# A change to a kernel

A Trainium2 kernel in raw Bass. Each change is traced through the code before it is run; then its result is given, and at the end why.

## The inputs

The reference program's inputs, by name, type and shape:

~~~text
x: float32 [4, 512, 512]
ctx_512: float32 [4, 512, 128]
L0_xattn_W0: float32 [8, 128, 64]
L0_xattn_a_self0: float32 [8, 64]
L0_xattn_a_neigh0: float32 [8, 64]
L0_xattn_b0: float32 [8, 64]
L0_xattn_W1: float32 [8, 512, 64]
L0_xattn_a_self1: float32 [8, 64]
L0_xattn_a_neigh1: float32 [8, 64]
L0_xattn_b1: float32 [8, 64]
L0_ffn_gate_w: float32 [8, 512]
L0_ffn_gate_proj: float32 [8, 352, 512]
L0_ffn_up_proj: float32 [8, 352, 512]
L0_ffn_down_proj: float32 [8, 512, 352]
L1_xattn_W_k: float32 [128, 128]
L1_xattn_b_k: float32 [128]
L1_xattn_ln_gamma: float32 [512]
L1_xattn_ln_beta: float32 [512]
L1_ffn_w_gate: float32 [512, 2048]
L1_ffn_w_up: float32 [512, 2048]
L1_ffn_w_down: float32 [2048, 512]
~~~

## The kernel

This version passes the check below. Parts that the changes do not touch are left out, as marked.

~~~python
from contextlib import ExitStack
import concourse.bass as bass
from concourse import mybir
F32 = mybir.dt.float32
F32R = mybir.dt.float32r
BF16 = mybir.dt.bfloat16
I32 = mybir.dt.int32
ALU = mybir.AluOpType
ACT = mybir.ActivationFunctionType
AX = mybir.AxisListType
P = 128
B, N, D = 4, 512, 512
T = B * N // P
TB = N // P
DC = D // P
CTX = 128
H, FO = 8, 64
E, FE = 8, 352
RE = -(-FE // P)
I = 2048
Q, RQ = I // (4 * P), 4
UNITS = Q * B
ORDER = [(b, (q - b) % Q) for b in range(B) for q in range(Q)]
# ... lines 24 to 29 stand in the diff
SLOPE = 0.2
MASK = 1e10
GAP_MIN = 65536.0
BOUND_MAX = 16000.0
LN2 = 0.6931472
EXP_SCALE = 1e-30
REAL = 2 * B * N // P + E - 1
NEXT, MORE = 16, 32
BIG = 65536.0
def load_expert(sp, rt, dram, e, gate_up=True, down=True):
    at = slice(e, e + 1) if isinstance(e, int) else bass.ds(e, 1)
    for d in range(DC if gate_up else 0):
        sp.dma_start(rt["raw_gu"][:, d], dram["moe_gu"][at, :, d].rearrange("o p k f -> (o p) k f")
                     ).then_inc(rt["ld_gu"], 16)
    for r in range(RE if down else 0):
        sp.dma_start(rt["raw_dn"][:, r], dram["moe_dn"][at, :, r].rearrange("o p n -> (o p) n")
                     ).then_inc(rt["ld_dn"], 16)
class Chain:
    def __init__(self, eng, sem):
        self.eng, self.sem, self.n = eng, sem, 0
# ... lines 50 to 57 left out
class Norm:
    def __init__(self, tag, sb, sem, X, ident, negh, banks, buffers=2, order=None, xn=None):
        self.order = order or [t % len(banks) for t in range(T)]
        self.X, self.ident, self.negh, self.banks, self.nb = X, ident, negh, banks, buffers
        self.stats = sb(tag + "stats", [P, TB, 6], F32)
        self.mv = sb(tag + "mean_var", [P, T, 2], F32)
        self.ve = sb(tag + "var_eps", [P, T], F32)
        self.rstd = sb(tag + "rstd", [P, T], F32)
        self.nmean = sb(tag + "minus_mean", [P, T], F32)
        self.xn = sb(tag + "xn", [P, buffers, D], F32) if xn is None else xn
        self.var_ready = sem(tag + "var_ready")
        self.rstd_ready = sem(tag + "rstd_ready")
        self.xn_ready = sem(tag + "xn_ready")
        self.turned = sem(tag + "turned")
        self.hi_done = sem(tag + "hi_done")
        self.lo_done = sem(tag + "lo_done")
# ... lines 74 to 121 left out
        before = [n for n in range(t) if self.order[n] == self.order[t]]
# ... lines 123 to 127 left out
    def act_hi(self, eng, t, hi):
        eng.wait_ge(self.turned, t + 1)
        eng.copy(hi, self.bank(t).rearrange("p (d n) -> p d n", d=DC)).then_inc(self.hi_done, 1)
# ... lines 131 to 134 left out
class Logits:
    XN, BANKS = 8, 3
    def __init__(self, sb, sem, outer, dram, x_t, turn_banks, LG, LT):
        self.dram, self.rt, self.X, self.ident, self.negh = dram, outer["route"], outer["X"], outer["ident"], outer["negh"]
        self.x_t, self.turn_banks, self.LG, self.LT = x_t, turn_banks, LG, LT
        self.gw = sb("gw", [P, DC, E])
        self.lgT = sb("lgT", [E, N])
        self.xn = sb("xn", [P, self.XN, D])
        self.st = sb("row_stats", [P, TB, 6])
        self.mv = sb("mean_var", [P, T, 2])
        self.ve = sb("var_eps", [P, T])
        self.rstd = sb("rstd", [P, T])
        self.nmean = sb("minus_mean", [P, T])
        self.ld_gw, self.var_ready, self.rstd_ready = sem("ld_gw"), sem("var_ready"), sem("rstd_ready")
        self.xn_ready, self.turned = sem("xn_ready"), sem("turned")
        self.x_copied = [sem(f"x_copied{c}") for c in range(B)]
        self.lg_done, self.lgT_done, self.lt_done, self.lg_made = (
            sem(n) for n in ("lg_done", "lgT_done", "lt_done", "lg_made"))
        self.xn_stored = [sem(f"xn_stored{k}") for k in range(self.XN)]
# ... lines 154 to 193 left out
    def turned_tile(self, eng, t):
        c, i = divmod(t, TB)
# ... lines 196 to 200 left out
    def act_copy(self, act, t):
        out, bank = self.turned_tile(act, t)
        act.copy(out, bank).then_inc(self.x_copied[t // TB], 1)
# ... lines 204 to 216 left out
    def act_logits(self, act, c):
# ... lines 218 to 220 left out
        act.copy(self.lgT[:, :], self.LG[0:E, :]).then_inc(self.lgT_done, 1)
# ... lines 222 to 233 left out
class Rank:
    J, HALF, CONST = 2 * T, T, 9
    def __init__(self, sb, sem, outer, lo, count_bank, idx_bank, tab_bank, got, index_ready, off_space, blk_space):
# ... lines 237 to 287 left out
        self.got, self.index_ready = got, index_ready
# ... lines 289 to 428 left out
    def pool_gather(self, pool):
        self.lo.wait_stored(pool)
        pool.wait_ge(self.token_made, 1)
        gather_rows(pool, self.rt, self.ident, 0, 0, self.got[0], self.index_ready)
def gather_rows(pool, rt, ident, g, b, got, index_ready):
# ... lines 434 to 437 left out
    pool.indirect_dma_start(out=rt["rows"][:, b, :], out_offset=None, in_=rt["xn_dram"],
                            in_offset=bass.IndirectOffsetOnAxis(ap=rt["index"][b][:, 0:1], axis=0)).then_inc(got, 16)
def route_again(nc, outer, dram):
    with ExitStack() as ctx:
        sems = []
        def sb(name, shape, dt=F32):
            return ctx.enter_context(nc.sbuf_tensor("rl_" + name, shape, dt))
        def sem(name):
            sems.append(nc.alloc_semaphore(name="rl_" + name))
            return sems[-1]
# ... lines 448 to 454 left out
        with nc.Block() as block:
            @block.sync
            def _(sp):
# ... lines 458 to 461 left out
            def _(pool):
# ... lines 463 to 465 left out
                pool.wait_ge(rt["got"][0], 16)
                rank.pool_gather(pool)
                pool.wait_ge(rank.got[0], 16)
            @block.tensor
            def _(pe):
# ... lines 471 to 478 left out
            def _(act):
# ... lines 480 to 487 left out
            def _(dve):
# ... lines 489 to 499 left out
def gat_rows(nc, outer, dram):
    X, ident, negh, flag = outer["X"], outer["ident"], outer["negh"], outer["flag"]
    with ExitStack() as ctx:
        def sb(name, shape, dt=F32):
            return ctx.enter_context(nc.sbuf_tensor("g_" + name, shape, dt))
        sems = []
        def sem(name):
            sems.append(nc.alloc_semaphore(name="ga_" + name))
            return sems[-1]
# ... lines 509 to 514 left out
        w_hi = sb("w_hi", [P, 1 + DC, D], F32R)
        w_lo = sb("w_lo", [P, 1 + DC, D], F32R)
# ... lines 517 to 552 left out
        rank = Rank(sb, sem, outer, lo, HBANK[3], HBANK[0], HBANK[1], outer["route"]["got"],
# ... lines 554 to 575 left out
        with nc.Block() as block:
            @block.sync
            def _(sp):
# ... lines 579 to 617 left out
            def _(pool):
# ... lines 619 to 659 left out
            def _(pe):
                def hidden(b, fc):
# ... lines 662 to 669 left out
                    product3(pe, HBANK[j % 4], w_hi[:, 0, s], w_lo[:, 0, s], c_hi[:, b, :], c_lo[:, b, :], True,
                             True).then_inc(h_done, 1)
                def features(b, m):
# ... lines 673 to 681 left out
                    for d in range(DC):
# ... lines 683 to 686 left out
                        ins = product3(pe, bank, h_hi[:, b % 2, d, s], h_lo[:, b % 2, d, s], w_hi[:, 1 + d, :],
                                       w_lo[:, 1 + d, :], False, d == DC - 1)
# ... lines 689 to 723 left out
            def _(act):
                def ctx_hi(b):
                    act.wait_ge(ld_c[b], 16)
                    act.copy(c_hi[:, b, :], c_raw[:, b, :]).then_inc(c_hi_done, 1)
# ... lines 728 to 734 left out
                def hidden_hi(j):
                    b, fc = divmod(j, DC)
# ... lines 737 to 739 left out
                    act.copy(h_hi[:, b % 2, fc, :], hbuf[:, j % 3, :]).then_inc(h_hi_done, 1)
# ... lines 741 to 752 left out
                def w1_hi(d):
                    act.copy(w_hi[:, 1 + d, :], w_raw[:, 1 + d, :]).then_inc(w_hi_done, 1)
                act.wait_ge(ld_w0, 16)
                act.copy(w_hi[:, 0, :], w_raw[:, 0, :]).then_inc(w_hi_done, 1)
                ctx_hi(0)
                act.wait_ge(first_made, 2)
                act.copy(first[:, :], first_raw[:, :]).then_inc(first_ready, 1)
# ... lines 760 to 771 left out
                act.copy(b1_hi[:, :], b1_row[:, :]).then_inc(b1_hi_done, 1)
# ... lines 773 to 815 left out
            def _(dve):
# ... lines 817 to 850 left out
                def hidden_lo(j):
                    b, fc = divmod(j, DC)
# ... lines 853 to 867 left out
                def w1_lo(d):
                    dve.wait_ge(w_hi_done, d + 2)
                    dve.tensor_tensor(w_lo[:, 1 + d, :], w_raw[:, 1 + d, :], w_hi[:, 1 + d, :].bitcast(F32),
# ... lines 871 to 873 left out
                dve.tensor_tensor(w_lo[:, 0, :], w_raw[:, 0, :], w_hi[:, 0, :].bitcast(F32),
# ... lines 875 to 976 left out
class LoopChain:
    def __init__(self, eng, sem, per, turn):
        self.eng, self.sem, self.per, self.turn, self.n = eng, sem, per, turn, 0
# ... lines 980 to 985 left out
def gat_general(nc, outer, dram):
    X, ident, negh, ps = (outer[k] for k in ("X", "ident", "negh", "ps"))
    with ExitStack() as ctx:
        def sb(name, shape, dt=F32):
            return ctx.enter_context(nc.sbuf_tensor("gg_" + name, shape, dt))
        sems = []
        def sem(name):
            sems.append(nc.alloc_semaphore(name="gg_" + name))
            return sems[-1]
# ... lines 995 to 1025 left out
        with nc.Block() as block:
            @block.sync
            def _(sp):
# ... lines 1029 to 1038 left out
            def _(pool):
# ... lines 1040 to 1048 left out
            def _(pe):
# ... lines 1050 to 1085 left out
            def _(act):
# ... lines 1087 to 1097 left out
            def _(dve):
# ... lines 1099 to 1158 left out
                                lc.end()
                            lc = LoopChain(dve, q["chain_z"], 3 if layer == 0 else 4, t)
                            lc.link(dve.tensor_tensor(z[:, :], z[:, :], bias[:, layer, :], ALU.add))
                            dve.tensor_scalar(ez[:, :], z[:, :], 0.0, None, ALU.min).then_inc(q["z_ready"], 1)
                            dve.wait_ge(q["ez_ready"], t + 1)
                            lc.link(dve.tensor_scalar(ez[:, :], ez[:, :], -1.0, None, ALU.add))
                            if layer == 0:
                                dve.scalar_tensor_tensor(out=z[:, :], in0=z[:, :], scalar=0.0, in1=ez[:, :],
                                                         op0=ALU.max, op1=ALU.add).then_inc(q["y_ready"], 1)
                                dve.wait_ge(q["y_turned"], t + 1)
                                lc.link(dve.tensor_copy(hT[:, :, bass.ds(t * P, P)],
                                                        ps[:, 5, :].rearrange("p (m n) -> p m n", m=DC)))
                            else:
                                lc.link(dve.scalar_tensor_tensor(out=z[:, :], in0=z[:, :], scalar=0.0, in1=ez[:, :],
                                                                 op0=ALU.max, op1=ALU.add))
                                lc.link(dve.tensor_tensor(X[:, bass.ds(t, 1), :], X[:, bass.ds(t, 1), :], z[:, :], ALU.add))
                            lc.end()
        nc.clear_and_free_semaphores(sems)
# ... lines 1177 to 1189 stand in the diff
        self.silu, self.hid_made = sem(tag + "silu"), sem(tag + "hid_made")
        self.hid_hi_done, self.hid_lo_done = sem(tag + "hid_hi_done"), sem(tag + "hid_lo_done")
        self.acc_done, self.acc_free = sem(tag + "acc_done"), sem(tag + "acc_free")
    def gate_bank(self, n, r):
        return self.GU[2 * (RQ * n + r) % 3]
    def up_bank(self, n, r):
        return self.GU[(2 * (RQ * n + r) + 1) % 3]
    @staticmethod
    def down_at(n):
        return 0 if n == UNITS - 1 and FIRST[SPLIT[n]] == n else 2
    def acc(self, n, i):
        return self.ACC[(TB * n + i) % 3]
    def load_gate_up(self, sp, src, s, r):
        if RQ * s + r >= self.SLOTS:
            sp.wait_ge(self.gate_up_lo, RQ * s + r - self.SLOTS + 1)
        k = r % self.SLOTS
        sp.dma_start(self.raw_gu[:, k, :, :], src[RQ * QUARTER[s] + r]).then_inc(self.ld_gu[k], 16)
    def load_down(self, sp, src, s, r):
        if RQ * s + r >= self.SLOTS:
# ... lines 1209 to 1241 stand in the diff
                pe.wait_ge((self.silu, self.hid_made)[m % 2], m // 2 + 1)
            for d in range(DC):
                w = slice(P * d, P * d + P)
                ins = product3(pe, bank, self.w_hi[r][:, j, w], self.w_lo[r][:, j, w], x_hi[:, d, :], x_lo[:, d, :],
# ... lines 1246 to 1253 stand in the diff
            at = slice(P * i, P * i + P)
            for r in range(RQ):
                ins = product3(pe, self.acc(n, i), self.hid_hi[:, r, at], self.hid_lo[:, r, at], self.w_hi[r][:, k, :],
                               self.w_lo[r][:, k, :], r == 0, r == RQ - 1)
            ins.then_inc(self.acc_done, 1)
    def act_silu(self, act, n, r, sg):
        k = RQ * n + r
        act.wait_ge(self.gates, k + 1)
        if k >= 2:
            act.wait_ge(self.hid_made, k - 1)
        act.activation(sg[:, k % 2, :], self.gate_bank(n, r), ACT.Silu).then_inc(self.silu, 1)
    def dve_hid(self, dve, n, r, sg, out):
        k = RQ * n + r
        dve.wait_ge(self.silu, k + 1)
        dve.wait_ge(self.products, k + 1)
        dve.tensor_tensor(out, sg[:, k % 2, :], self.up_bank(n, r), ALU.mult).then_inc(self.hid_made, 1)
def moe(nc, outer, dram):
    X, ident, ps, sem, rt = (outer[k] for k in ("X", "ident", "ps", "sem", "route"))
    FP = RE * P
    kd = outer["kv"]
    with ExitStack() as ctx:
        def sb(name, shape, dt=F32):
            return ctx.enter_context(nc.sbuf_tensor("m_" + name, shape, dt))
        rows, got = rt["rows"], rt["got"]
# ... lines 1278 to 1313 left out
        with nc.Block() as block:
            @block.sync
            def _(sp):
                def reload(e1):
                    sp.wait_ge(gu_lo, e1 + 1)
                    load_expert(sp, rt, dram, e1 + 1, down=False)
                    sp.wait_ge(dn_lo, e1 + 1)
                    load_expert(sp, rt, dram, e1 + 1, gate_up=False)
# ... lines 1322 to 1330 left out
                load_expert(sp, rt, dram, 1, down=False)
                sp.wait_ge(dn_lo, 1)
                load_expert(sp, rt, dram, 1, gate_up=False)
# ... lines 1334 to 1343 left out
            def _(pool):
                def split_down(e1, at):
                    pool.wait_ge(dn_hi, e1 + 1)
                    pool.tensor_tensor(rt["dn_w_lo"][:, at], rt["raw_dn"], rt["dn_w_hi"][:, at].bitcast(F32),
                                       ALU.subtract).then_inc(dn_lo, 1)
                def body(g, j, i):
                    if not isinstance(g, int):
                        pool.wait_ge(x_turned, g)
                        gather_rows(pool, rt, ident, g + 3, j % 4, got[j % 4], rt["index_ready"])
# ... lines 1353 to 1355 left out
                for g in range(1, 4):
                    gather_rows(pool, rt, ident, g, g, got[g], rt["index_ready"])
                split_down(1, slice(1, 2))
                pipeline(pool, body)
                pool.wait_ge(got[REAL % 4], 16 * (REAL // 4 + 1))
# ... lines 1361 to 1363 left out
            def _(pe):
                def turn_rows(b, loads):
                    pe.wait_ge(got[b], 16 * loads)
# ... lines 1367 to 1380 left out
                def down(g, k, entry):
                    w = bass.ds((entry + 1) & 1, 1)
                    pe.wait_ge(h_lo_done, g + 1)
                    pe.wait_ge(y_done, g + 1)
                    pe.wait_ge(dn_lo, number(entry))
                    for r in range(RE):
                        ins = product3(pe, ACC[k], hT_hi[:, k, r, :], hT_lo[:, k, r, :], rt["dn_w_hi"][:, w, r, :],
                                       rt["dn_w_lo"][:, w, r, :], r == 0, r == RE - 1)
                    ins.then_inc(down_done, 1)
                entries = {}
                def body(g, j, i):
# ... lines 1392 to 1405 left out
                    down(g - 1, 1 - k, last)
# ... lines 1407 to 1414 left out
                down(REAL - 1, 0, entries["last"])
            @block.scalar
            def _(act):
# ... lines 1418 to 1420 left out
                def hidden_hi(g, k):
                    act.wait_ge(h_turned, g + 1)
                    act.copy(hT_hi[:, k, :, :], HB.rearrange("p (r n) -> p r n", r=RE)).then_inc(h_hi_done, 1)
                def rows_hi(g, k):
                    act.wait_ge(x_turned, g + 1)
                    act.copy(xT_hi[:, k, :, :], XB.rearrange("p (d n) -> p d n", d=DC)).then_inc(x_hi_done, 1)
                def result(g, k, stores):
                    act.wait_ge(down_done, g + 1)
                    act.wait_ge(stored[k], 16 * stores)
                    act.copy(y[:, k, :], ACC[k]).then_inc(y_done, 1)
                def split(e1, at, ds):
                    act.wait_ge(ld_gu, 16 * DC * e1 + 16 * DC)
                    for d in ds:
                        act.copy(rt["gu_w_hi"][:, at, d], rt["raw_gu"][:, d].unsqueeze(1)).then_inc(gu_hi, 1)
# ... lines 1435 to 1450 left out
                act.copy(rt["dn_w_hi"][:, 0], rt["raw_dn"]).then_inc(dn_hi, 1)
# ... lines 1452 to 1457 left out
                for name in ("wk", "c"):
                    act.copy(kd[name + "_hi"][:, :], kd[name + "_raw"][:, :]).then_inc(kd["hi"], 1)
                result(REAL - 1, 0, (REAL - 1) // 2 + 1)
            @block.vector
            def _(dve):
# ... lines 1463 to 1480 left out
                def split_down(e1, at):
                    dve.wait_ge(ld_dn, 16 * RE * e1 + 16 * RE)
                    dve.tensor_copy(rt["dn_w_hi"][:, at], rt["raw_dn"].unsqueeze(1)).then_inc(dn_hi, 1)
# ... lines 1484 to 1499 left out
                dve.tensor_tensor(rt["dn_w_lo"][:, 0], rt["raw_dn"], rt["dn_w_hi"][:, 0].bitcast(F32),
# ... lines 1501 to 1511 left out
def image_attention(nc, outer, dram):
    X, ident, negh, ps, sem, rt = (outer[k] for k in ("X", "ident", "negh", "ps", "sem", "route"))
    with ExitStack() as ctx:
        def sb(name, shape, dt=F32):
            return ctx.enter_context(nc.sbuf_tensor("a_" + name, shape, dt))
        fxn = sb("pair", [P, TB, D])
        pair = [rt["rows"][:, k, :] for k in range(TB)] + [fxn[:, k, :] for k in range(TB)]
        x_hi = sb("x_hi", [P, DC, N], F32R)
        x_lo = sb("x_lo", [P, DC, N], F32R)
# ... lines 1521 to 1545 left out
        u = outer["units"]
        fx_hi, fx_lo = u.x_hi[0], u.x_lo[0]
# ... lines 1548 to 1564 left out
        with nc.Block() as block:
            @block.sync
            def _(sp):
# ... lines 1568 to 1575 left out
            def _(pool):
# ... lines 1577 to 1596 left out
                u.pool_gate_up(pool, 0, 0)
                frstd_of(1)
                u.pool_gate_up(pool, 0, 1)
            @block.tensor
            def _(pe):
# ... lines 1602 to 1616 left out
                for j in range(TB):
                    s = slice(N + CTX * j, N + CTX * j + CTX)
                    ins = product3(pe, OB, first_hi[:, s], first_lo[:, s], x_hi[:, j, :], x_lo[:, j, :], j == 0, j == TB - 1)
# ... lines 1620 to 1636 left out
            def _(act):
                for b in range(B):
                    hi, _ = key(b)
                    act.wait_ge(kvT_made, b + 1)
                    act.copy(hi[:, 0:N], kvT[:, :]).then_inc(kvT_hi_done, 1)
                    act.wait_ge(kv_turned, b + 1)
                    act.copy(hi[:, N:2 * N], KTB).then_inc(kv_hi_done, 1)
                for i in (0, 2):
                    for t in (i, i + 1):
                        norm.act_norm(act, t)
                    for t in (i, i + 1):
                        norm.act_hi(act, t, x_hi[:, :, P * t:P * t + P])
                act.wait_ge(o_done, 1)
                act.copy(o_hi[:, :], OB).then_inc(o_hi_done, 1)
# ... lines 1651 to 1656 left out
                def fhi_of(t):
                    act.wait_ge(fturned, t + 1)
                    act.copy(fx_hi[:, :, P * t:P * t + P], FX[t % 2].rearrange("p (d n) -> p d n", d=DC)
# ... lines 1660 to 1669 left out
            def _(dve):
# ... lines 1671 to 1741 left out
                for i in range(TB):
                    s = slice(P * i, P * i + P)
                    norm.dve_lo(dve, i, x_hi[:, :, s], x_lo[:, :, s])
# ... lines 1745 to 1765 left out
class Later:
    HALVES, HN = 6, N // 2
    def __init__(self, sb, outer):
        self.X, self.ident, self.negh, self.rt = (outer[k] for k in ("X", "ident", "negh", "route"))
        self.keys, self.u, sem = outer["keys"], outer["units"], outer["sem"]
        self.AT = [outer["ps"][:, 6 + i, :] for i in range(2)]
        self.xn = self.rt["rows"][:, 2:4, :]
        self.y = outer["kv"]["c_raw"][:, 2 * N:4 * N].rearrange("p (i n) -> p i n", i=2)
        M = 2 * self.HALVES
        self.o_hi, self.o_lo = (sb("l_" + n, [P, self.HN], F32R) for n in ("o_hi", "o_lo"))
        self.nmean, self.ve, self.rstd = (sb("l_" + n, [P, 2, M]) for n in ("nmean", "var_eps", "rstd"))
        self.stats = sb("l_stats", [P, 2, 2, 6])
        self.mv = sb("l_mean_var", [P, 2, M, 2])
        self.st = sb("l_st", [P, 2, 6])
        self.smv = sb("l_smv", [P, M, 2])
        self.sve, self.rs, self.nmax, self.den, self.rden = (sb("l_" + n, [P, M]) for n in
                                                             ("sve", "rs", "nmax", "den", "rden"))
        self.got = [sem(f"l_got{i}") for i in range(2)]
        self.added = sem("l_added")
        self.var_ready, self.rstd_ready, self.xn_ready, self.turned, self.hi_done, self.lo_done = (
            [sem(f"l_{n}{k}") for k in range(2)] for n in ("var", "rstd", "xn", "turned", "hi", "lo"))
        self.o_done, self.o_hi_done, self.o_lo_done = sem("l_o_done"), sem("l_o_hi_done"), sem("l_o_lo_done")
        self.sim_done, self.sim_free, self.svar_ready, self.rs_ready = (
            sem("l_" + n) for n in ("sim_done", "sim_free", "svar_ready", "rs_ready"))
        self.y_ready, self.prob_ready, self.x_added = sem("l_y_ready"), sem("l_prob_ready"), sem("l_x_added")
        self.chain_sem = sem("l_chain")
    def link_by(self, chain):
        self.link = chain.link
    def halves(self, h):
        cols = slice(self.HN * (h % 2), self.HN * (h % 2) + self.HN)
        b = 1 + h // 2
        fed = self.u.x_hi[b % 2][:, :, cols], self.u.x_lo[b % 2][:, :, cols]
# ... lines 1798 to 1805 left out
    def fetch(self, pool, h, k):
        for i in range(2):
            if k == 1:
                pool.wait_ge(self.added, 4 * h + i + 1)
            elif h >= 1:
                pool.wait_ge(self.turned[0], 2 * h)
            j = 2 * (TB + 2 * h + i) + k
            pool.indirect_dma_start(out=self.xn[:, i, :], out_offset=None, in_=self.rt["y_dram"],
                                    in_offset=bass.IndirectOffsetOnAxis(ap=self.rt["slot"][:, j:j + 1], axis=0)
                                    ).then_inc(self.got[i], 16)
# ... lines 1816 to 1827 left out
    def pe_turn(self, pe, k, h):
        for i in range(2):
# ... lines 1830 to 1833 left out
            elif h >= 1:
# ... lines 1835 to 1838 left out
    def pe_context(self, pe, h):
        (x_hi, x_lo), _ = self.halves(h)
        pe.wait_ge(self.lo_done[0], 2 * h + 2)
        for j in range(TB):
            s = slice(N + CTX * j, N + CTX * j + CTX)
            ins = product3(pe, self.AT[0][:, 0:self.HN], self.keys["hi"][:, h // 2, s], self.keys["lo"][:, h // 2, s],
                           x_hi[:, j, :], x_lo[:, j, :], j == 0, j == TB - 1)
# ... lines 1846 to 1858 left out
    def act_hi(self, act, k, h):
        hi = self.halves(h)[k][0]
        for i in range(2):
            act.wait_ge(self.turned[k], 2 * h + i + 1)
            act.copy(hi[:, :, P * i:P * i + P], self.four(self.AT[i])).then_inc(self.hi_done[k], 1)
    def act_o_hi(self, act, h):
        act.wait_ge(self.o_done, h + 1)
        act.copy(self.o_hi[:, :], self.AT[0][:, 0:self.HN]).then_inc(self.o_hi_done, 1)
# ... lines 1867 to 1872 left out
    def dve_add(self, dve, h, k):
        for i in range(2):
            t = TB + 2 * h + i
            dve.wait_ge(self.got[i], 16 * (2 * h + k + 1))
# ... lines 1877 to 1933 left out
def later_plan():
    plan = {}
    for h in range(Later.HALVES):
        a, c = 12 * h, 12 * h + 6
        steps = {"fetch0": a - 5, "add0": a - 4, "add1": a, "norm0": a + 1, "turn0": a + 3, "context": a + 4,
                 "similar": a + 5, "centre": c, "scores": c + 1, "exp": c + 2, "prob": c + 2, "norm1": c + 3,
                 "turn1": c + 5}
        if h == 0:
            steps.update(fetch0=None, add0=None, add1=1, norm0=2, context=6, similar=7, centre=7, scores=7)
        for name, slot in steps.items():
            plan.setdefault((name, slot), []).append(h)
    return plan
def ffn(nc, outer, dram, out):
    X, ps, sem, rt = (outer[k] for k in ("X", "ps", "sem", "route"))
    HN = N // 2
    with ExitStack() as ctx:
        def sb(name, shape, dt=F32):
            return ctx.enter_context(nc.sbuf_tensor("f_" + name, shape, dt))
        u, later = outer["units"], outer["later"]
# ... lines 1953 to 1960 stand in the diff
        hid = sb("hid", [P, RQ, N])
        mag = outer["kv"]["c_raw"][:, 0:2 * N].rearrange("p (r n) -> p r n", r=RQ)
        spare = outer["raw"][:, 6 * D:6 * D + 5 * HN].bitcast(BF16).rearrange("p (k n) -> p k n", k=10)
# ... lines 1964 to 2008 stand in the diff
                    sp.dma_start(out[B - 1][:, i:i + 1, :], X[:, t:t + 1, :]).then_inc(stored, 16)
                sp.wait_ge(stored, 16 * (B - 1 + TB))
            @block.gpsimd
            def _(pool):
                def slot_work(slot):
                    for h in due("centre", slot):
                        later.pool_rs(pool, h)
                    for h in due("add1", slot):
                        later.pool_rstd(pool, 0, h)
                    for h in due("prob", slot):
                        later.pool_rstd(pool, 1, h)
                    for h in due("fetch0", slot):
                        later.fetch(pool, h, 0)
                    for h in due("add0", slot):
                        later.fetch(pool, h, 1)
                for r in range(2, RQ):
                    u.pool_gate_up(pool, 0, r)
                    slot_work(r - 1)
                slot_work(RQ - 1)
# ... lines 2028 to 2056 stand in the diff
                    for h in due("turn0", slot):
                        later.pe_turn(pe, 0, h)
                    for h in due("context", slot):
                        later.pe_context(pe, h)
                    for h in due("similar", slot):
                        later.pe_similar(pe, h)
                    for h in due("turn1", slot):
                        later.pe_turn(pe, 1, h)
                for r in range(1, RQ):
                    slot_work(r)
                    u.pe_gate_up(pe, 0, r)
                for n in range(1, UNITS):
                    for r in range(RQ):
                        slot_work(6 * n + r)
                        if r == 0 and n % Q == 0:
                            pe.wait_ge(later.lo_done[1], TB * (n // Q))
                        u.pe_gate_up(pe, n, r)
                    slot_work(6 * n + 4)
                    pe.wait_ge(u.hid_lo_done, RQ * n)
                    u.pe_down(pe, n - 1, (0, 1))
                    slot_work(6 * n + 5)
                    u.pe_down(pe, n - 1, (2, 3))
                for k in range(2):
                    pe.wait_ge(u.hid_lo_done, RQ * LAST + k + 1)
                    u.pe_down(pe, LAST, (2 * k, 2 * k + 1))
            @block.scalar
            def _(act):
# ... lines 2084 to 2100 left out
                        act.wait_ge(mag_free, 2 * n + k)
                    act.activation(mag[:, :, :], hid[:, :, HN * k:HN * k + HN], ACT.Abs).then_inc(mag_ready, 1)
                def round_hid(n):
                    act.wait_ge(masked, 2 * n + 2)
                    if n >= 1:
                        act.wait_ge(u.acc_done, TB * n)
                    for r in range(RQ):
                        act.copy(hid_hi[:, r, :], hid[:, r, :]).then_inc(u.hid_hi_done, 1)
                for r in range(1, RQ):
                    if r >= 2:
                        u.act_gate_up(act, 0, r)
                    early(r)
                    u.act_silu(act, 0, r - 1, sg)
                    late(r)
                for r in range(RQ - 1):
                    u.act_gate_up(act, 1, r)
                u.act_silu(act, 0, RQ - 1, sg)
                size(0, 0)
# ... lines 2119 to 2126 stand in the diff
                        if r == 0:
                            round_hid(n - 1)
                        for s in gate:
                            if r >= 1:
                                u.act_gate_up(act, s, r - 1)
                        for s in down:
# ... lines 2133 to 2144 stand in the diff
                    size(n, 1)
                    early(6 * n + 5)
                for k in range(2):
                    half = slice(HN * k, HN * k + HN)
                    act.wait_ge(masked, 2 * LAST + k + 1)
                    act.wait_ge(u.acc_done, TB * (LAST - 1) + 2 * k + 2)
                    act.copy(hid_hi[:, :, half], hid[:, :, half]).then_inc(u.hid_hi_done, 1)
            @block.vector
            def _(dve):
                chain = Chain(dve, dve_chain)
                link = chain.link
                later.link_by(chain)
                def pre(slot):
                    for h in due("turn0", slot):
                        later.dve_lo(dve, 0, h)
                    for h in due("context", slot):
                        later.dve_o_lo(dve, h)
                    for h in due("turn1", slot):
# ... lines 2163 to 2212 left out
                def evac(n, *tiles):
                    for i in tiles:
                        t = TB * ORDER[n][0] + i
                        dve.wait_ge(u.acc_done, TB * n + i + 1)
# ... lines 2217 to 2224 left out
                for n in range(1, UNITS):
# ... lines 2226 to 2234 left out
                        post(6 * n + r)
                    evac(n - 1, 0)
                    pre(6 * n + 4)
                    keep_two(n, 0)
                    pre(6 * n + 5)
                    evac(n - 1, 1, 2)
                    if n == LAST:
                        split_half(n, 0)
                    keep_two(n, 1)
                    if n == LAST:
                        split_half(n, 1)
                    evac(n - 1, 3)
                evac(LAST, 0, 1, 2, 3)
def build(nc, dram, out):
    with ExitStack() as ctx:
        def sem(name):
            return ctx.enter_context(nc.semaphore(name))
        def sb(name, shape, dt=F32):
# ... lines 2253 to 2258 stand in the diff
            "flag": sb("flag", [1, 1], I32),
            "ps": ctx.enter_context(nc.psum_tensor("ps", [P, 8, 512], F32)),
            "ld_gu": [sem(f"ld_gate_up{r}") for r in range(2)],
            "ld_dn": [sem(f"ld_down{r}") for r in range(RQ)],
            "pool_const": sem("pool_const"),
        }
        raw = sb("raw", [P, (2 * DC * FE) + RE * D])
        gu, dn = 2 * DC * FE, RE * D
        outer["raw"] = raw
        outer["raw_gu"] = raw[:, 0:4 * D].rearrange("p (s k n) -> p s k n", s=2, k=2)
        outer["raw_dn"] = raw[:, 4 * D:6 * D].rearrange("p (s n) -> p s n", s=2)
        route_ = outer["route"] = {
            "raw_gu": raw[:, 0:gu].rearrange("p (d k f) -> p d k f", d=DC, k=2),
            "raw_dn": raw[:, gu:gu + dn].rearrange("p (r n) -> p r n", r=RE),
            "slot": sb("slot", [P, 2 * T], I32),
            "weight": sb("weight", [P, T, 2]),
            "token": sb("token", [P, REAL + 1], I32),
            "table": sb("table", [1, REAL], I32),
# ... lines 2277 to 2280 left out
            "got": [sem(f"e_got{k}") for k in range(4)],
            "index_ready": sem("e_index_ready"),
            "xn_dram": nc.dram_tensor("xn_scratch", (B * N, D), F32, kind="Internal").ap(),
            "y_dram": nc.dram_tensor("y_scratch", (REAL * P, D), F32, kind="Internal").ap(),
            **{k: sem("e_" + k) for k in ("ld_gu", "ld_dn", "gu_hi", "dn_hi")},
        }
        outer["gat_rows"] = [nc.dram_tensor(f"gat_rows{b}", (N, D), F32, kind="Internal").ap() for b in range(B)]
        outer["gat_arg"] = [nc.dram_tensor(f"gat_arg{b}", (N, 1), I32, kind="Internal").ap() for b in range(B)]
# ... lines 2289 to 2291 left out
            gat_general(nc, outer, dram)
            route_again(nc, outer, dram)
        with ExitStack() as kv_inputs, ExitStack() as experts:
            kv = outer["kv"] = {"loaded": sem("kv_loaded"), "hi": sem("kv_hi")}
            for name, shape, dt in (("c_raw", [P, B * N], F32), ("c_hi", [P, B * N], F32R), ("c_lo", [P, B * N], F32R),
                                    ("wk_raw", [P, CTX], F32), ("wk_hi", [P, CTX], F32R), ("wk_lo", [P, CTX], F32R),
                                    ("bk", [P, 1], F32)):
                kv[name] = kv_inputs.enter_context(nc.sbuf_tensor("kv_" + name, shape, dt))
            for name, shape in (("gu_w", [P, 2, DC, 2, FE]), ("dn_w", [P, 2, RE, D])):
                for part in ("_hi", "_lo"):
                    route_[name + part] = experts.enter_context(nc.sbuf_tensor(name + part, shape, F32R))
            moe(nc, outer, dram)
            experts.close()
            with ExitStack() as last:
                def sb_last(name, shape, dt=F32):
                    return last.enter_context(nc.sbuf_tensor(name, shape, dt))
                outer["keys"] = {
                    **{name: sb_last("k_" + name, [P, B - 1, 2 * N], F32R) for name in ("hi", "lo")},
# ... lines 2310 to 2317 stand in the diff
def kernel(x, ctx_512, L0_xattn_W0, L0_xattn_a_self0, L0_xattn_a_neigh0, L0_xattn_b0, L0_xattn_W1,
           L0_xattn_a_self1, L0_xattn_a_neigh1, L0_xattn_b1, L0_ffn_gate_w, L0_ffn_gate_proj, L0_ffn_up_proj,
           L0_ffn_down_proj, L1_xattn_W_k, L1_xattn_b_k, L1_xattn_ln_gamma, L1_xattn_ln_beta, L1_ffn_w_gate,
           L1_ffn_w_up, L1_ffn_w_down):
    import numpy as np
    from concourse import bacc
    from concourse.bass_utils import run_bass_kernel_spmd
    def heads(w):
        return w.transpose(1, 0, 2).reshape(-1, P, H * FO).transpose(1, 0, 2)
    pad = ((0, 0), (0, RE * P - FE), (0, 0))
    def expert_in(w):
        return w.reshape(E, FE, DC, P).transpose(0, 3, 2, 1)
    def quartet_in(w):
        return w.reshape(DC, P, Q, P, RQ).transpose(2, 4, 1, 0, 3).reshape(Q * RQ, P, D)
    a = {k: np.asarray(v) for k, v in locals().items() if hasattr(v, "shape")}
    arrays = {
        "x": a["x"].reshape(B, TB, P, D).transpose(0, 2, 1, 3),
# ... lines 2335 to 2349 left out
        "ffn_dn": a["L1_ffn_w_down"].reshape(Q, P, RQ, D).transpose(0, 2, 1, 3).reshape(Q * RQ, P, D),
# ... lines 2351 to 2353 left out
    for name, v in arrays.items():
        in_map["in_" + name] = np.ascontiguousarray(v)
        dram[name] = nc.dram_tensor("in_" + name, v.shape, mybir.dt.from_np(v.dtype), kind="ExternalInput").ap()
    out = nc.dram_tensor("out", (B, P, TB, D), F32, kind="ExternalOutput").ap()
# ... lines 2358 to 2360 left out
~~~

## The check

Each version is built for the chip and then run in the instruction-level simulator with its race detector on. The run must end, and the outputs must be finite and agree with the reference within bounds. A version can fail by a data race, a semaphore race, a deadlock, NaN or inf, wrong values, a read of memory that it has not written, or a refusal by the build. The simulator fills memory that was never written with NaN and refuses most reads of bytes that still belong to an earlier tile.

## Change 1, to the kernel above

~~~diff
--- before.py
+++ after.py
@@ -24,6 +24,7 @@
 SPLIT = [sum(ORDER[k][1] != ORDER[k - 1][1] for k in range(1, n + 1)) for n in range(UNITS)]
 FIRST = [SPLIT.index(s) for s in range(SPLIT[-1] + 1)]
 QUARTER = [ORDER[n][1] for n in FIRST]
+KEPT = Q
 EPS = 1e-5
 EPS_ATT = 1e-6
 SCALE = float(D) ** -0.5
@@ -1177,13 +1178,18 @@
         nc.all_engine_barrier()
 class Units:
     SLOTS = 2
-    def __init__(self, tag, outer, w_hi, w_lo, x_hi, x_lo):
+    def __init__(self, tag, outer, w, x_hi, x_lo):
         ps = outer["ps"]
-        self.w_hi, self.w_lo, self.x_hi, self.x_lo = w_hi, w_lo, x_hi, x_lo
+        self.w, self.w_hi, self.w_lo, self.x_hi, self.x_lo = [], [], [], x_hi, x_lo
+        for t in w:
+            self.add_weights(t)
         self.raw_gu, self.raw_dn, self.ld_gu, self.ld_dn = (outer[k] for k in ("raw_gu", "raw_dn", "ld_gu", "ld_dn"))
         self.GU = [ps[:, k, :] for k in range(3)]
         self.ACC = [ps[:, 3 + k, :] for k in range(3)]
         sem = outer["sem"]
+        self.store = outer["nc"].dram_tensor("w_scratch", (Q * RQ, P, 2, 3, D), F32, kind="Internal").ap()
+        self.kept_gu, self.kept_dn, self.got_gu, self.got_dn, self.got_last = (
+            [sem(f"{tag}{name}{r}") for r in range(RQ)] for name in ("kept_gu", "kept_dn", "got_gu", "got_dn", "got_last"))
         self.gate_up_hi, self.gate_up_lo = sem(tag + "gate_up_hi"), sem(tag + "gate_up_lo")
         self.down_hi, self.down_lo = sem(tag + "down_hi"), sem(tag + "down_lo")
         self.gates, self.products = sem(tag + "gates"), sem(tag + "products")
@@ -1209,33 +1215,60 @@
             sp.wait_ge(self.down_lo, RQ * s + r - self.SLOTS + 1)
         k = r % self.SLOTS
         sp.dma_start(self.raw_dn[:, k, :], src[RQ * QUARTER[s] + r]).then_inc(self.ld_dn[k], 16)
+    def add_weights(self, t):
+        self.w.append(t)
+        self.w_hi.append(t[:, 0])
+        self.w_lo.append(t[:, 1])
+    def keep_gate_up(self, sp, s, r):
+        sp.wait_ge(self.gate_up_lo, RQ * s + r + 1)
+        sp.dma_start(self.store[RQ * QUARTER[s] + r, :, :, 0:2, :], self.w[r][:, :, 0:2, :].bitcast(F32)
+                     ).then_inc(self.kept_gu[r], 16)
+    def keep_down(self, sp, s, r):
+        sp.wait_ge(self.down_lo, RQ * s + r + 1)
+        sp.dma_start(self.store[RQ * QUARTER[s] + r, :, :, 2, :], self.w[r][:, :, 2, :].bitcast(F32)
+                     ).then_inc(self.kept_dn[r], 16)
+    def fetch_gate_up(self, pool, s, r):
+        pool.wait_ge(self.kept_gu[r], 16 * KEPT)
+        pool.wait_ge(self.products, RQ * (FIRST[s] - 1) + r + 1)
+        pool.dma_start(self.w[r][:, :, 0:2, :], self.store[RQ * QUARTER[s] + r, :, :, 0:2, :]).then_inc(self.got_gu[r], 16)
+    def fetch_down(self, pool, s, r):
+        k = self.down_at(FIRST[s])
+        pool.wait_ge(self.kept_dn[r], 16 * KEPT)
+        got = self.got_dn if k == 2 else self.got_last
+        if k == 2:
+            pool.wait_ge(self.acc_done, TB * FIRST[s])
+        else:
+            pool.wait_ge(self.products, RQ * FIRST[s] + r + 1)
+        pool.dma_start(self.w[r][:, :, k, :], self.store[RQ * QUARTER[s] + r, :, :, 2, :]).then_inc(got[r], 16)
     def loads(self, s, r):
         return 16 * (RQ // self.SLOTS * s + r // self.SLOTS + 1)
     def act_gate_up(self, act, s, r):
         act.wait_ge(self.ld_gu[r % self.SLOTS], self.loads(s, r))
         if s >= 1:
+            act.wait_ge(self.kept_gu[r], 16 * s)
             act.wait_ge(self.products, RQ * (FIRST[s] - 1) + r + 1)
         act.copy(self.w_hi[r][:, 0:2, :], self.raw_gu[:, r % self.SLOTS, :, :]).then_inc(self.gate_up_hi, 1)
     def act_down(self, act, s, r):
         act.wait_ge(self.ld_dn[r % self.SLOTS], self.loads(s, r))
-        if FIRST[s] == UNITS - 1:
-            act.wait_ge(self.products, RQ * FIRST[s] + r + 1)
-        elif s >= 1:
+        if s >= 1:
+            act.wait_ge(self.kept_dn[r], 16 * s)
             act.wait_ge(self.acc_done, TB * FIRST[s])
-        act.copy(self.w_hi[r][:, self.down_at(FIRST[s]), :], self.raw_dn[:, r % self.SLOTS, :]).then_inc(self.down_hi, 1)
+        act.copy(self.w_hi[r][:, 2, :], self.raw_dn[:, r % self.SLOTS, :]).then_inc(self.down_hi, 1)
     def pool_gate_up(self, pool, s, r):
         pool.wait_ge(self.gate_up_hi, RQ * s + r + 1)
         pool.tensor_tensor(self.w_lo[r][:, 0:2, :], self.raw_gu[:, r % self.SLOTS, :, :],
                            self.w_hi[r][:, 0:2, :].bitcast(F32), ALU.subtract).then_inc(self.gate_up_lo, 1)
     def pool_down(self, pool, s, r):
         pool.wait_ge(self.down_hi, RQ * s + r + 1)
-        k = self.down_at(FIRST[s])
-        pool.tensor_tensor(self.w_lo[r][:, k, :], self.raw_dn[:, r % self.SLOTS, :], self.w_hi[r][:, k, :].bitcast(F32),
+        pool.tensor_tensor(self.w_lo[r][:, 2, :], self.raw_dn[:, r % self.SLOTS, :], self.w_hi[r][:, 2, :].bitcast(F32),
                            ALU.subtract).then_inc(self.down_lo, 1)
     def pe_gate_up(self, pe, n, r):
         c = ORDER[n][0] % 2
         x_hi, x_lo = self.x_hi[c], self.x_lo[c]
-        pe.wait_ge(self.gate_up_lo, RQ * SPLIT[n] + r + 1)
+        if SPLIT[n] < KEPT:
+            pe.wait_ge(self.gate_up_lo, RQ * SPLIT[n] + r + 1)
+        else:
+            pe.wait_ge(self.got_gu[r], 16 * (SPLIT[n] - KEPT + 1))
         for j, bank in ((0, self.gate_bank(n, r)), (1, self.up_bank(n, r))):
             m = 2 * (RQ * n + r) + j - 3
             if m >= 0:
@@ -1246,8 +1279,15 @@
                                d == 0, d == DC - 1)
             ins.then_inc((self.gates, self.products)[j], 1)
     def pe_down(self, pe, n, tiles):
-        pe.wait_ge(self.down_lo, RQ * (SPLIT[n] + 1))
         k = self.down_at(n)
+        if SPLIT[n] < KEPT:
+            pe.wait_ge(self.down_lo, RQ * (SPLIT[n] + 1))
+        else:
+            for r in range(RQ):
+                if k == 2:
+                    pe.wait_ge(self.got_dn[r], 16 * (SPLIT[n] - KEPT + 1))
+                else:
+                    pe.wait_ge(self.got_last[r], 16)
         for i in tiles:
             if TB * n + i >= 3:
                 pe.wait_ge(self.acc_free, TB * n + i - 2)
@@ -1953,8 +1993,7 @@
         u.x_hi.append(sb("x_hi1", [P, DC, N], F32R))
         u.x_lo.append(sb("x_lo1", [P, DC, N], F32R))
         for r in range(2, RQ):
-            u.w_hi.append(sb(f"w_hi{r}", [P, 3, D], F32R))
-            u.w_lo.append(sb(f"w_lo{r}", [P, 3, D], F32R))
+            u.add_weights(sb(f"w{r}", [P, 2, 3, D], F32R))
         hid_hi, hid_lo = (outer["kv"][name][:, :].rearrange("p (r n) -> p r n", r=RQ) for name in ("c_hi", "c_lo"))
         u.hid_hi, u.hid_lo = hid_hi, hid_lo
         sg = rt["rows"][:, 0:2, :]
@@ -1964,45 +2003,48 @@
         beats, tally = spare[:, 0:6, :], spare[:, 6:10, :]
         mag_ready, mag_free, masked, dve_chain = sem("f_mag_ready"), sem("f_mag_free"), sem("f_masked"), sem("f_dve_chain")
         stored = sem("f_stored")
-        S, LAST = len(QUARTER), UNITS - 1
+        LAST = UNITS - 1
         plan = later_plan()
         def due(name, slot):
             return plan.get((name, slot), ())
         def starts(n):
             return n < UNITS and FIRST[SPLIT[n]] == n
+        def made(n):
+            s = (SPLIT[n],) if starts(n) else ()
+            return (s, ()) if n < UNITS and SPLIT[n] < KEPT else ((), s)
         with nc.Block() as block:
             @block.sync
             def _(sp):
                 def gate_up(s, r):
-                    if s < S:
+                    if s < KEPT:
                         u.load_gate_up(sp, dram["ffn_gu"], s, r)
                 def down(s, r):
-                    if s < S:
+                    if s < KEPT:
                         u.load_down(sp, dram["ffn_dn"], s, r)
-                gate_up(0, 2)
-                gate_up(0, 3)
-                gate_up(1, 0)
-                gate_up(1, 1)
+                def gate_up_round(s):
+                    for r in range(RQ):
+                        t, k = divmod(RQ * s + r + u.SLOTS, RQ)
+                        gate_up(t, k)
+                        u.keep_gate_up(sp, s, r)
+                def down_round(s):
+                    for r in range(RQ):
+                        t, k = divmod(RQ * s + r + u.SLOTS, RQ)
+                        down(t, k)
+                        u.keep_down(sp, s, r)
+                gate_up_round(0)
                 for n in range(UNITS):
                     if n >= 1 and starts(n - 1):
                         s = SPLIT[n - 1]
-                        down(s, 2)
-                        down(s, 3)
-                        down(s + 1, 0)
-                        down(s + 1, 1)
+                        if s < KEPT:
+                            down_round(s)
                     if starts(n + 1):
                         s = SPLIT[n + 1]
-                        gate_up(s, 2)
-                        gate_up(s, 3)
-                        gate_up(s + 1, 0)
-                        gate_up(s + 1, 1)
+                        if s < KEPT:
+                            gate_up_round(s)
                     if n % Q == 1 and n > Q:
                         c = n // Q - 1
                         sp.wait_ge(u.acc_free, TB * Q * (c + 1))
                         sp.dma_start(out[c], X[:, TB * c:TB * c + TB, :]).then_inc(stored, 16)
-                if starts(LAST):
-                    down(SPLIT[LAST], 2)
-                    down(SPLIT[LAST], 3)
                 for i in range(TB):
                     t = TB * (B - 1) + i
                     sp.wait_ge(u.acc_free, TB * LAST + i + 1)
@@ -2028,29 +2070,28 @@
                 for r in range(RQ):
                     u.pool_gate_up(pool, 1, r)
                 for n in range(1, UNITS):
-                    down = (SPLIT[n - 1],) if starts(n - 1) else ()
-                    gate = (SPLIT[n + 1],) if starts(n + 1) else ()
+                    down, down_new = made(n - 1)
+                    gate, gate_new = made(n + 1)
                     for s in down:
                         u.pool_down(pool, s, 0)
                         u.pool_down(pool, s, 1)
+                    for s in down_new:
+                        for r in range(RQ):
+                            u.fetch_down(pool, s, r)
                     slot_work(6 * n)
                     for s in down:
                         u.pool_down(pool, s, 2)
                         u.pool_down(pool, s, 3)
-                    for s in gate:
-                        u.pool_gate_up(pool, s, 0)
-                    slot_work(6 * n + 1)
-                    for s in gate:
-                        u.pool_gate_up(pool, s, 1)
-                    slot_work(6 * n + 2)
-                    for s in gate:
-                        u.pool_gate_up(pool, s, 2)
-                    slot_work(6 * n + 3)
-                    for s in gate:
-                        u.pool_gate_up(pool, s, 3)
-                if starts(LAST):
                     for r in range(RQ):
-                        u.pool_down(pool, SPLIT[LAST], r)
+                        for s in gate:
+                            u.pool_gate_up(pool, s, r)
+                        for s in gate_new:
+                            u.fetch_gate_up(pool, s, r)
+                        if r < RQ - 1:
+                            slot_work(6 * n + r + 1)
+                for s in made(LAST)[1]:
+                    for r in range(RQ):
+                        u.fetch_down(pool, s, r)
             @block.tensor
             def _(pe):
                 def slot_work(slot):
@@ -2119,8 +2160,7 @@
                 u.act_gate_up(act, 1, RQ - 1)
                 size(0, 1)
                 for n in range(1, UNITS):
-                    down = (SPLIT[n - 1],) if starts(n - 1) else ()
-                    gate = (SPLIT[n + 1],) if starts(n + 1) else ()
+                    (down, _), (gate, _) = made(n - 1), made(n + 1)
                     for r in range(RQ):
                         early(6 * n + r)
                         u.act_silu(act, n, r, sg)
@@ -2133,12 +2173,8 @@
                             if r < 2:
                                 u.act_down(act, s, 2 * r)
                                 u.act_down(act, s, 2 * r + 1)
-                        if n == LAST and starts(n) and r >= 1:
-                            u.act_down(act, SPLIT[n], r - 1)
                         late(6 * n + r)
                     early(6 * n + 4)
-                    if n == LAST and starts(n):
-                        u.act_down(act, SPLIT[n], RQ - 1)
                     size(n, 0)
                     for s in gate:
                         u.act_gate_up(act, s, RQ - 1)
@@ -2253,6 +2289,7 @@
             return ctx.enter_context(nc.sbuf_tensor(name, shape, dt))
         outer = {
             "sem": sem,
+            "nc": nc,
             "X": sb("x", [P, T, D]),
             "ident": sb("ident", [P, P]),
             "negh": sb("minus_half", [P, TB]),
@@ -2310,8 +2347,8 @@
                     **{name: sb_last("k_" + name, [P, N]) for name in ("gamma", "beta")},
                 }
                 x_hi, x_lo = ([sb_last(f"f_{name}0", [P, DC, N], F32R)] for name in ("x_hi", "x_lo"))
-                w_hi, w_lo = ([sb_last(f"f_{name}{r}", [P, 3, D], F32R) for r in range(2)] for name in ("w_hi", "w_lo"))
-                outer["units"] = Units("f_", outer, w_hi, w_lo, x_hi, x_lo)
+                w = [sb_last(f"f_w{r}", [P, 2, 3, D], F32R) for r in range(2)]
+                outer["units"] = Units("f_", outer, w, x_hi, x_lo)
                 outer["later"] = Later(sb_last, outer)
                 image_attention(nc, outer, dram)
                 ffn(nc, outer, dram, out)
~~~

### Trace

**Step 1. The hunks in order.**
- `KEPT = Q`: new constant, 4.
- `Units.__init__`: `w_hi[r]`, `w_lo[r]` become views `t[:, 0]`, `t[:, 1]` of one `[P, 2, 3, D]` tile. New DRAM `w_scratch` and 20 semaphores `kept_gu/kept_dn/got_gu/got_dn/got_last`.
- New `keep_*` (SP stores w to DRAM) and `fetch_*` (Pool loads it back). `act_gate_up`/`act_down` gain `kept` waits. `act_down`/`pool_down` write plane 2 only.
- `pe_gate_up`, `pe_down`: wait on `got_*` from split 4 on.
- `ffn`: `add_weights` for r = 2, 3; `made(n)`; SP rounds; Pool, ACT loops rebuilt; the LAST special cases of SP and ACT removed.
- `build`: `"nc"` entry, `w` allocation.

**Step 2. The schedule in numbers.** Q = 4, RQ = 4, UNITS = 16, TB = 4. The quarters are 0,1,2,3 | 3,0,1,2 | 2,3,0,1 | 1,2,3,0. SPLIT is 0,1,2,3,3,4,5,6,6,7,8,9,9,10,11,12. FIRST is 0,1,2,3,5,6,7,9,10,11,13,14,15 and QUARTER is 0,1,2,3,0,1,2,3,0,1,2,3,0. Splits 0 to 3 cover each quarter once, so `store[RQ * QUARTER[s] + r]` is written once per index, 16 indices in all. Splits 4 to 12 read only indices that were written.

**Step 3. Shapes and legality.** `w[r][:, :, 0:2, :]` is [P,2,2,D] and so is `store[..., 0:2, :]`; plane 2 is [P,2,D] on both sides. Partition is dim 0. The store goes F32 to F32 through `bitcast(F32)`, so SP makes no cast. The fetch goes from F32 to an F32R destination, which the Trainium skill's DMA page calls a cast, allowed only from GpSimd; `pool.dma_start` is that. Both parts were written as F32R outputs, so casting them again should not alter them. A fetch has about 256 runs of at most 4 KiB, far from a descriptor limit.

**Step 4. Space and semaphores.** A tile of 2·3·512·4 bytes equals the former two tiles of 3·512·4 each. SBUF does not grow. Twenty semaphores are added to a total that cannot be formed from the printed lines.

**Step 5. Do the loads keep their order?** `gate_up_round(0)`: divmod(r + 2, 4) gives (0,2),(0,3),(1,0),(1,1), the old set. The load of (0,2) waits `gate_up_lo` ≥ 1 and `keep(0,0)` waits 1; the last pair waits 4 and 4. Round 3 yields t = 3, 3, 4, 4, and `if s < KEPT` drops t = 4. The first loads, (0,0) and (0,1), are in left-out lines, as before.

**Step 6. Can SP and ACT lock up?** SP order: round 0; n=0: round 1; n=1: down 0, round 2; n=2: down 1, round 3; n=3: down 2; n=4: down 3. `act_gate_up(1,0)` needs `kept_gu[0]` ≥ 16, from round 0. ACT at n=1 does `act_down(0,0..3)` and then reaches gate (2,2), whose load comes after down 0's keeps. Those need `down_lo` = 4, which Pool gives by `pool_down(s, 2)` and `(s, 3)` before its gate work. `act_gate_up(2,0)` needs 32, from round 1, already past. At n=2, gate (3,0) needs 48 from round 2, whose last keep waits `gate_up_lo` = 12, made at the end of ACT and Pool n=1. At n=4, `act_down(3,r)` needs `kept_dn` ≥ 48, from down 2 in SP n=3. No cycle appears. The first output DMA is at n=5, after all keeps.

**Step 7. Is w overwritten while it is being stored?** For s ≤ 3, ACT writes hi only after `kept[r]` ≥ 16·s, that is after store s−1 landed; Pool writes lo after `gate_up_hi`, hence after ACT. The fetch waits 64, which is all four stores of slot r. That also orders the DRAM write before the DRAM read by full DMA completion.

**Step 8. Is w overwritten while PE reads it?** The fetch for s=4 waits `products` ≥ 4·4 + r + 1 = 17 + r, the up product of unit 4 round r; its gate product is earlier on PE, and matmuls complete in program order. For s=7 it is 33 + r, unit 8, which shares split 6 with unit 7. For s=12 it is 57 + r, unit 14. Plane 2 for s=4 waits `acc_done` ≥ 20, units 0 to 4; for s=11, 56, units up to 13.

**Step 9. Last split.** `down_at(15)` = 0. `fetch_down(12, r)` waits `products` ≥ 61 + r, so unit 15's gate and up products of round r are done before plane 0 is replaced. The same wait implies that `got_gu[r]` reached 144 for s=12, so the two DMAs to plane 0 are ordered. Plane 2 still serves unit 14 meanwhile. `pe_down(15)` waits `got_last[r]` ≥ 16 and reads plane 0.

**Step 10. Can two fetches fill one wait?** The DMA page warns of two DMAs in flight on one semaphore. `got_gu[r]` for s+1 is issued after PE products that waited on s. `got_dn[r]` for s+1 waits `acc_done` that needed s. The s=12 fetch would overlap s=11's, and it has `got_last`. The `kept` increments of one r are separated by ACT's wait. Counts: `got_dn` ends at 8·16 = 128 = 16·(11−3), which `pe_down(14)` asks; `got_gu` ends at 9·16 = 144.

**Step 11. Does Pool's added waiting block `slot_work`?** At n=4 Pool does slot 24, waits products 17, then slot 25. PE's product (n, r) follows PE's slot 6n+r, and Pool has finished that slot. Its slot work falls on residues 0 to 2 of 6 (fetch0 at 1, add0 at 2, centre at 0, or at 1 for h = 0), all still called. `fetch_down` at n waits `acc_done` 4(n−1), from the end of PE unit n−1, which needs only Pool slots up to 6(n−1)+3. DVE's `evac(n - 2, …)` lies in its loop n−1. PE reaching down at unit n needs `got_dn`, issued at Pool's loop head n. No circle.

**Step 12. Removed ACT and Pool waits.** From split 4, ACT no longer waits for products through `act_gate_up`. `act_silu` has its own `gates` and `hid_made`; `round_hid` has `masked` and `acc_done`. The x buffers are guarded by `turned`, incremented on PE after its earlier matmuls. `Later.fetch` has `added` and `turned[0]`. `made(16)` returns empty, since `starts` tests `n < UNITS` first. The raw buffers are not loaded after t = 3. DVE's left-out lines cannot be checked here.

**Step 13. Weighing.** No fault was found. The riskiest new access is the fetch into plane 0 for the last unit, closed by `pool.wait_ge(self.products, RQ * FIRST[s] + r + 1)`, and `got_last` keeps its count apart. What remains open is the semaphore total and unseen lines. A pass is expected.

Verdict before the run: it passes the check (chance of passing: 85 in 100).

### Result

The version passed the check. It also gave the right result on a Trainium2 chip.

## Why change 1 passed

A near version failed with a semaphore race:

~~~text
SemaphoreRace: PE (I-10138) waits for semaphore $146 f_got_dn0 >= 128, which can be met by Pool (I-7324) (incremented it to 128) and also by Pool (I-7336) (incremented it to 144): on hardware the wait may pass after either.
~~~

From that version to this one:

~~~diff
--- before.py
+++ after.py
@@ -1189,6 +1189,6 @@
         sem = outer["sem"]
         self.store = outer["nc"].dram_tensor("w_scratch", (Q * RQ, P, 2, 3, D), F32, kind="Internal").ap()
-        self.kept_gu, self.kept_dn, self.got_gu, self.got_dn = (
-            [sem(f"{tag}{name}{r}") for r in range(RQ)] for name in ("kept_gu", "kept_dn", "got_gu", "got_dn"))
+        self.kept_gu, self.kept_dn, self.got_gu, self.got_dn, self.got_last = (
+            [sem(f"{tag}{name}{r}") for r in range(RQ)] for name in ("kept_gu", "kept_dn", "got_gu", "got_dn", "got_last"))
         self.gate_up_hi, self.gate_up_lo = sem(tag + "gate_up_hi"), sem(tag + "gate_up_lo")
         self.down_hi, self.down_lo = sem(tag + "down_hi"), sem(tag + "down_lo")
@@ -1235,9 +1235,10 @@
         k = self.down_at(FIRST[s])
         pool.wait_ge(self.kept_dn[r], 16 * KEPT)
+        got = self.got_dn if k == 2 else self.got_last
         if k == 2:
             pool.wait_ge(self.acc_done, TB * FIRST[s])
         else:
             pool.wait_ge(self.products, RQ * FIRST[s] + r + 1)
-        pool.dma_start(self.w[r][:, :, k, :], self.store[RQ * QUARTER[s] + r, :, :, 2, :]).then_inc(self.got_dn[r], 16)
+        pool.dma_start(self.w[r][:, :, k, :], self.store[RQ * QUARTER[s] + r, :, :, 2, :]).then_inc(got[r], 16)
     def loads(self, s, r):
         return 16 * (RQ // self.SLOTS * s + r // self.SLOTS + 1)
@@ -1279,10 +1280,13 @@
             ins.then_inc((self.gates, self.products)[j], 1)
     def pe_down(self, pe, n, tiles):
+        k = self.down_at(n)
         if SPLIT[n] < KEPT:
             pe.wait_ge(self.down_lo, RQ * (SPLIT[n] + 1))
         else:
             for r in range(RQ):
-                pe.wait_ge(self.got_dn[r], 16 * (SPLIT[n] - KEPT + 1))
-        k = self.down_at(n)
+                if k == 2:
+                    pe.wait_ge(self.got_dn[r], 16 * (SPLIT[n] - KEPT + 1))
+                else:
+                    pe.wait_ge(self.got_last[r], 16)
         for i in tiles:
             if TB * n + i >= 3:
~~~

The weakest place is the last down projection. `down_at(15)` is 0, so split 12's weights go to plane 0 while split 11's plane 2 still serves unit 14. `fetch_down` for split 12 therefore waits on `products` ≥ 61 + r, and on `kept_dn`, which the earlier splits have already met, but not on `acc_done`, and its DMA can be in flight beside split 11's.

In the near version both raised `got_dn[r]`. The wait for unit 14 is 16 * (11 - 4 + 1) = 128, and the message says that this wait on `f_got_dn0` can be met by the Pool increment to 128 and also by the one to 144. By count those two are the fetches of splits 11 and 12 for r = 0: in the near version `got_dn[0]` rises by 16 per split from split 4, so split 11 brings it to 128 and split 12 to 144.

The lines `got = self.got_dn if k == 2 else self.got_last` and `.then_inc(got[r], 16)` give the plane 0 fetch its own count, and `pe_down` waits on `got_last[r]` where k is 0. Every plane 2 fetch after split 4's waits `acc_done` of units that had already waited on the previous count, so no two increments of `got_dn[r]` overlap.

The rule comes from the message, and the DMA page agrees: two DMAs in flight sharing one semaphore can satisfy early a wait that counts only one of them; here each was given its own.

The trace in hindsight. The forecast was right. Step 10 decided it: "The s=12 fetch would overlap s=11's, and it has `got_last`", with `got_dn` ending at 128, where the near version's message shows it running on to 144. Step 9 adds the order on plane 0.

Recounted, SPLIT, FIRST, QUARTER, 17 + r, 61 + r, 128 and 144 hold. Steps 5 and 12 leaned in part on left-out lines, the first loads and DVE's code. The semaphore total left open in step 4 is settled: the version built and ran.

To carry over. When loads gain a second destination with a weaker wait, check whether a load to each can be in flight at once on one semaphore, and whether the earlier wait could be met by the later increment.
